# A change to a kernel

A Trainium2 kernel in raw Bass. Each change is traced through the code before it is run; then its result is given, and at the end why.

## The inputs

From the reference program:

~~~python
kernel_name = 'mk_gnn_resnorm_d2_gnn_r32_5ffcd7'
_drawn_inputs = setup_inputs
def setup_inputs(seed: int=0):
    np.random.seed(seed)
    _w = jnp.asarray
    def _rec_inputs():
        import jax
        import jax.numpy as jnp
        _gk = jax.random.key(seed)
        x = -0.000202 + 1 * jax.random.normal(jax.random.fold_in(_gk, 1), (3125, 128), jnp.float32)
        _s = jax.random.randint(jax.random.fold_in(_gk, 2), (50000,), 0, 3125, jnp.int32)
        _d = jax.random.randint(jax.random.fold_in(_gk, 3), (50000,), 0, 3125, jnp.int32)
        _loop = jnp.arange(3125, dtype=jnp.int32)
        src = jnp.concatenate([_s, _d, _loop])
        dst = jnp.concatenate([_d, _s, _loop])
        _o = jnp.argsort(dst, stable=True)
        src = src[_o]
        dst = dst[_o]
        return (x, src, dst)
    x, src, dst = _rec_inputs()
    def _L0_gnn_setup():
        import jax, jax.numpy as jnp
        import numpy as np
        K = 3
        ALPHA = 0.5
        key = jax.random.key(seed)
        k1, k2, k3, k4 = jax.random.split(key, 4)
        N, E, D_IN, D_OUT = (50000, 20000, 128, 128)
        h = jax.random.normal(k1, (N, D_IN), dtype=jnp.float32)
        W = jax.random.normal(k2, (D_OUT, D_IN), dtype=jnp.float32) * (1.0 / np.sqrt(D_IN))
        src = jax.random.randint(k3, (E,), 0, N, dtype=jnp.int64)
        dst = jax.random.randint(k4, (E,), 0, N, dtype=jnp.int64)
        return {'h': h, 'W': W, 'src': src, 'dst': dst}
    _L0_gnn_all = _L0_gnn_setup()
    _L0_gnn_in = {k: v for k, v in _L0_gnn_all.items() if k in ('W',)}
    del _L0_gnn_all
    def _L1_gnn_setup():
        import jax, jax.numpy as jnp
        import numpy as np
        N_NODES = 50000
        N_EDGES = 25000
        H = 128
        LN_EPS = 1e-05
        key = jax.random.key(seed)
        ks = jax.random.split(key, 8)
        x = jax.random.normal(ks[0], (N_NODES, H), dtype=jnp.float32)
        edge_index = jax.random.randint(ks[1], (2, N_EDGES), 0, N_NODES, dtype=jnp.int64)
        W1 = jax.random.normal(ks[2], (2 * H, H), dtype=jnp.float32) * 0.02
        b1 = jnp.zeros((H,), dtype=jnp.float32)
        W2 = jax.random.normal(ks[3], (H, 1), dtype=jnp.float32) * 0.02
        b2 = jnp.zeros((1,), dtype=jnp.float32)
        gamma = jnp.ones((H,), dtype=jnp.float32)
        beta = jnp.zeros((H,), dtype=jnp.float32)
        return {'x': x, 'edge_index': edge_index, 'W1': W1, 'b1': b1, 'W2': W2, 'b2': b2, 'gamma': gamma, 'beta': beta}
    _L1_gnn_all = _L1_gnn_setup()
    _L1_gnn_in = {k: v for k, v in _L1_gnn_all.items() if k in ('W1', 'b1', 'W2', 'b2', 'gamma', 'beta')}
    del _L1_gnn_all
    return {'x': x, 'src': src, 'dst': dst, 'L0_gnn_W': _L0_gnn_in['W'], 'L1_gnn_W1': _L1_gnn_in['W1'], 'L1_gnn_b1': _L1_gnn_in['b1'], 'L1_gnn_W2': _L1_gnn_in['W2'], 'L1_gnn_b2': _L1_gnn_in['b2'], 'L1_gnn_gamma': _L1_gnn_in['gamma'], 'L1_gnn_beta': _L1_gnn_in['beta']}
def setup_inputs(seed=0):
    import zlib
    import numpy as np
    out = dict(_drawn_inputs(seed))
    spreads = {'L1_gnn_b1': (0.0, 0.8), 'L1_gnn_gamma': (1.0, 0.2), 'L1_gnn_beta': (0.0, 0.1)}
    factors = {'L1_gnn_W1': 5.882, 'L1_gnn_W2': 5.657}
    for name, (base, spread) in spreads.items():
        noise = np.random.default_rng([zlib.crc32(name.encode()), seed]).standard_normal(out[name].shape)
        drawn = base * np.exp(spread * noise) if base else spread * noise
        out[name] = jnp.asarray(drawn.astype(out[name].dtype))
    for name, factor in factors.items():
        out[name] = (out[name] * factor).astype(out[name].dtype)
    return out
~~~

## The kernel

This version passes the check below. Parts that the changes do not touch are left out, as marked.

~~~python
import concourse.bass as bass
from concourse import mybir
from contextlib import ExitStack
def gnn_kernel(nc, x, src, dst, w0, w1, b1, w2, b2, gamma, beta, out):
    f32, i32 = mybir.dt.float32, mybir.dt.int32
    f16, f8 = mybir.dt.float16, mybir.dt.float8e4
    ALU, ACT = mybir.AluOpType, mybir.ActivationFunctionType
    ET = mybir.EngineType
    P = 128
    N, D = x.shape
    E = src.shape[0]
    NB = -(-N // P)
    NPAD = NB * P
    JW = 20
    CODES = NB * JW
    TPB = 4
    BPS = 4
    TPS = TPB * BPS
    BE = TPB * P
    SB = -(-E // (TPS * P))
    T = SB * TPS
    NBAT = SB * BPS
    TILES = -(-E // P)
    BATCHES = -(-TILES // TPB)
    TB = -(-T // P)
    QR = P // BPS
# ... lines 27 to 35 left out
    GT = 2 * TPB
    OFF_MAX = JW - TW
    KW = 4
    AWAY = 128.0
    MW = NB * TW
# ... lines 41 to 49 stand in the diff
    G_FIRST = 12
    HD = P // 2
    BUCKETS = NB + 1
# ... lines 53 to 58 stand in the diff
    TOTAL = UNITS * DENSE
    STEPS = TOTAL + LEAD + 3
    assert BUCKETS % 2 == 0 and UNITS >= 13 and BATCHES_POOLED <= STEPS - 3 - RAMP and UNITS * 8 <= P
# ... lines 62 to 70 left out
        return sum(b is not None for b in batch_at[0:max(s + 1, 0)])
# ... lines 72 to 86 left out
        return next((hs for hs in range(HALF_BLOCKS) if sorted_at(hs) + lag == s), None)
# ... lines 88 to 95 left out
    with ctx:
        def sb(name, shape, dt):
            return ctx.enter_context(nc.sbuf_tensor(name, shape, dt))
        def sem(name):
            return ctx.enter_context(nc.semaphore(name))
        bank = [ctx.enter_context(nc.psum_tensor(f"bank{i}", [P, 512], f32)) for i in range(8)]
        src_table = nc.dram_tensor("src_table", (NPAD, 2 * D), f32, kind="Internal").ap()
# ... lines 103 to 109 stand in the diff
        hx = hx_words[:, 0:NB * D].rearrange("p (b k) -> p b k", k=D)
        ys_words = sb("ys", [P, max(NB * D, 2 * TB * P)], f32)
# ... lines 112 to 117 left out
        region = sb("region", [P, max(NB * NPAD // 4, 2 * TPS * 2 * D + 8192)], f32)
        count = region[:, 0:NB * NPAD // 4].bitcast(f8).rearrange("p (h d) -> p h d", h=NB)
        count_bytes = region[:, 0:NB * NPAD // 4].bitcast(u8).rearrange("p (h d) -> p h d", h=NB)
        def carve(block, taken, sizes, dt=f32):
            words = 1
            for n in sizes:
                words *= n
            words = words // 2 if dt == f16 else words
            view = block[:, taken[0]:taken[0] + words]
            taken[0] += words
            view = view.bitcast(dt) if dt != f32 else view
            if len(sizes) == 1:
                return view
            if len(sizes) == 2:
                return view.rearrange("p (a b) -> p a b", b=sizes[1])
            return view.rearrange("p (a b c) -> p a b c", b=sizes[1], c=sizes[2])
        aggT = sb("aggT", [P, max(NPAD, TB * P)], f32)
        taken = [0]
        G = carve(region, taken, [2 * TPS, 4 * D], f16)
# ... lines 137 to 143 stand in the diff
        slots_here = [carve(region, taken, [8 * P], f16) for _ in range(3)]
        hot = [carve(region, taken, [2, HD, 2], f16) for _ in range(2)]
        hot_weights = [carve(region, taken, [4, HD, 2], f16) for _ in range(3)]
        hot_end = taken[0]
        y_rows = [carve(region, taken, [2, 4 * D], f16) for _ in range(4)]
# ... lines 149 to 152 left out
        q_pair = [carve(region, taken, [2, D], f16) for _ in range(2)]
# ... lines 154 to 157 left out
        taken = [reused]
# ... lines 159 to 164 left out
        taken = [0]
# ... lines 166 to 182 left out
        scaled_high = carve(u1_words, [3 * T + NBAT], [NBAT])
        code = sb("code", [P, T], f16)
# ... lines 185 to 190 stand in the diff
        basebc = sb("basebc", [P, NBAT], f32)
        base = {k: sb(f"base{k}", [1, NBAT + 4], i32) for k in (0, 4)}
        rowid = sb("rowid", [P, SB], f32)
        step_f = sb("step_f", [P, NBAT], f32)
        one = sb("one", [P, 1], f32)
        iota = sb("iota", [P, 512], f16)
        twice = sb("twice", [P, MW, 2], f16)
        ident = sb("ident", [P, P], f32)
        ones = sb("ones", [1, P], f32)
        place = sb("place", [P, 1], f32)
# ... lines 201 to 210 left out
        stage = sb("stage", [P, GT * MW + 2 * GT * P + 2 * NB * KW], f32)
        one_hots = ((stage, 0), (stage, stage_words), (aggT, TB * P), (hx_words, 0), (hx_words, stage_words))
        M, L, K = [], [], []
        for block, first in one_hots:
# ... lines 215 to 220 left out
        taken = [0]
# ... lines 222 to 225 left out
        key_hot = [carve(stage, taken, [NB + 1, REACH], f16) for _ in range(2)]
        running = carve(stage, taken, [NB + 1, REACH], f16)
        G_last = carve(stage, sorted_end, [TPS - G_FIRST, 4 * D], f16)
# ... lines 229 to 237 stand in the diff
        dst_here = [carve(stage, taken, [REACH], f16) for _ in range(2)]
        place_here = carve(stage, taken, [REACH], f16)
        half_ids = carve(stage, taken, [HALF_BLOCKS])
        landed = carve(stage, taken, [1])
        landed_marks = carve(stage, taken, [DENSE * UNITS * 4], f16)
        starts_f = carve(stage, taken, [HALF_BLOCKS])
        starts = carve(stage, taken, [HALF_BLOCKS], i32)
        assert taken[0] <= stage.shape[1]
# ... lines 246 to 252 stand in the diff
        key_of = carve(ys_words, taken, [T])
        dst_of = carve(ys_words, taken, [T], f16)
        src_of = carve(ys_words, taken, [T], f16)
        assert taken[0] <= NB * D
        taken = [0]
# ... lines 258 to 262 left out
        taken = [0]
# ... lines 264 to 304 left out
        verdict_sums = sb("verdict_sums", [P, 3], f32)
        flag_f = sb("flag_f", [1, 3], f32)
# ... lines 307 to 336 left out
        hop_psum = sem("hop_psum")
# ... lines 338 to 352 left out
        y_split = sem("y_split")
        pq_split = sem("pq_split")
        high_part = sem("high_part")
        p_tabled = [sem(f"p_tabled{i}") for i in range(2)]
        q_tabled = [sem(f"q_tabled{i}") for i in range(2)]
# ... lines 358 to 360 left out
        ohT_ready = sem("ohT_ready")
        s_psum = sem("s_psum")
# ... lines 363 to 378 left out
        sort_set = sem("sort_set")
# ... lines 380 to 382 left out
        q_loaded = [sem(f"q_loaded{i}") for i in range(2)]
# ... lines 384 to 390 left out
        slots_copied = sem("slots_copied")
        slots_stored = sem("slots_stored")
        slots_loaded = [sem(f"slots_loaded{i}") for i in range(3)]
# ... lines 394 to 396 left out
        turned_ready = sem("turned_ready")
        pair_psum = sem("pair_psum")
# ... lines 399 to 401 left out
        parts_copied = sem("parts_copied")
# ... lines 403 to 406 left out
        flag_ready = sem("flag_ready")
# ... lines 408 to 424 left out
        chain = {n: sem(f"chain_{n}") for n in (
            "prep", "hop0", "hop1", "hop2", "norm", "verdict", "last", "s_set", "s_edges", "s_nodes", "s_last",
            "keys", "rows", "sort")}
        block = ctx.enter_context(nc.Block())
        def chained(eng, name, before, length):
            done = [0]
            def link(ins=None):
                if ins is None:
                    assert done[0] == length, (name, done[0])
                    return
                done[0] += 1
                ins.then_inc(chain[name], 1)
                eng.wait_ge(chain[name], before + done[0])
            return link
        def load_four(engine, table, n, most):
            _, vals = nc.values_load_multi_w_load_instructions(
                table[0:1, bass.ds(n * BPS, BPS)], engines=[engine], min_val=0, max_val=most,
                skip_runtime_bounds_check_because="targets lie in 0..N-1, padding is N, places are clamped")
            return vals
        def load_row(engine, table, first, most, size):
            _, vals = nc.values_load_multi_w_load_instructions(
# ... lines 446 to 448 left out
        def in_pairs(eng, body, first, end, peeled=1):
# ... lines 450 to 511 left out
        def _(sp):
            whole, full = E // (P * P), (E % (P * P)) // P
            at = whole * P * P
            sp.wait_ge(pads_set, 2)
            for a, ap in enumerate((src, dst)):
# ... lines 517 to 522 left out
                if E % P:
                    sp.dma_start(rows[full:full + 1, a, whole, 0:E % P],
                                 ap[at + full * P:E].rearrange("(p i) -> p i", p=1)).then_inc(idx_loaded, 16)
# ... lines 526 to 529 left out
            sp.dma_start(xs[0:N - whole * P, whole, :], x[whole * P:N, :]).then_inc(x_loaded, 16)
            sp.dma_start(w0s[:, :], w0).then_inc(w_loaded, 16)
            sp.dma_start(w1s[:, :, :], w1.rearrange("(a k) j -> k a j", a=2)).then_inc(w_loaded, 16)
            for i, a in enumerate((b1, w2.rearrange("k o -> (k o)"), gamma, beta)):
                sp.dma_start(vec[:, i, :], a.rearrange("(o k) -> o k", o=1).broadcast_to([P, D]))\
                  .then_inc(w_loaded, 16)
# ... lines 536 to 549 stand in the diff
                    sp.wait_ge(y_split, c + 1)
                    sp.dma_start(src_split[c * P:(c + 1) * P, 2 * D:4 * D], y_table[:, c, :]).then_inc(y_tabled[p], 16)
                if c < 2:
                    return
                sp.wait_ge(pq_split, c - 1)
                sp.dma_start(src_split[(c - 2) * P:(c - 1) * P, 0:2 * D], p_table[:, c - 2, :]).then_inc(p_tabled[p], 16)
                sp.dma_start(tgt_split[(c - 2) * P:(c - 1) * P, :].rearrange("p (a k) -> p a k", a=2),
                             q16[p][:, :, :]).then_inc(q_tabled[p], 16)
            for s in range(2 * NB):
                hs = sort_of(s, 6)
# ... lines 560 to 611 stand in the diff
            for g, (b0, b_end) in enumerate(LAST_GROUPS):
                sp.wait_ge(res_ready, g + 1)
                whole = min(b_end, N // P)
# ... lines 615 to 622 left out
            with where_needed(sp):
# ... lines 624 to 627 left out
                sp.dma_start(xs[0:N - whole * P, whole, :], x[whole * P:N, :]).then_inc(x_loaded, 16)
# ... lines 629 to 631 left out
                def general_tables(b):
                    sp.wait_ge(s_rows_ready, b + 1)
                    hold(sp, b)
                    here = bass.ds(b * P, P)
                    sp.dma_start(src_table[here, 0:D], Ps[0][:, :]).then_inc(s_rows_tabled, 16)
                    sp.dma_start(src_table[here, D:2 * D], t1[0][:, :]).then_inc(s_rows_tabled, 16)
                    sp.dma_start(tgt_table[here, :], Qs[0][:, :]).then_inc(s_rows_tabled, 16)
                over_blocks(sp, general_tables)
                def general_store(b):
# ... lines 641 to 643 left out
                    sp.dma_start(out[bass.ds(b * P, size), :], res[0][0:size, 0, :]).then_inc(s_stored, 16)
# ... lines 645 to 647 left out
        def _(g):
            nc.gpsimd.memset(rows[:, 0, E // (P * P):TB, :], NPAD + P).then_inc(pads_set, 1)
            nc.gpsimd.memset(rows[:, 1, E // (P * P):TB, :], N).then_inc(pads_set, 1)
            nc.gpsimd.memset(xs[:, NB - 1, :], 0.0).then_inc(pads_set, 1)
            nc.gpsimd.memset(ident[:, :], 0.0).then_inc(consts_set, 1)
            nc.gpsimd.iota(iota[:, :], pattern=[[1, 512]], base=0, channel_multiplier=0,
                           allow_small_or_imprecise_dtypes=True)
# ... lines 655 to 660 stand in the diff
                           allow_small_or_imprecise_dtypes=True)
            nc.gpsimd.iota(first_targets[:, :], pattern=[[0, 1]], base=FIRST_BLOCK * P, channel_multiplier=HD,
                           allow_small_or_imprecise_dtypes=True)
            g.wait_ge(consts_set, 1)
            nc.gpsimd.affine_select(out=ident[:, :], in_=ident[:, :], compare_op=ALU.not_equal, fill=1.0,
                                    base=0, pattern=[[-1, P]], channel_multiplier=1).then_inc(consts_set, 1)
# ... lines 667 to 669 left out
            nc.gpsimd.memset(count_bytes[:, :, N:NPAD], 0).then_inc(pads_cleared, 1)
# ... lines 671 to 678 left out
            link(nc.gpsimd.affine_select(out=fold[:, 0:P], in_=fold[:, 0:P], compare_op=ALU.is_gt, fill=0.0,
                                         base=0, pattern=[[1, P]], channel_multiplier=-1))
            link(nc.gpsimd.tensor_copy(earlier[:, :], fold[:, 0:P]))
            nc.gpsimd.tensor_copy(ident16[:, :], ident[:, :]).then_inc(ident16_set, 1)
            def sort_keys(hs):
# ... lines 684 to 686 left out
                at = g.value_load(starts[0:1, hs:hs + 1], min_val=0, max_val=T - REACH)
                here = bass.ds(at, REACH)
                if hs >= 2:
                    g.wait_ge(loads_ready, hs - 1)
                    g.wait_ge(chain["sort"], 4 * (hs - 2) + 1)
# ... lines 692 to 696 left out
            def sort_loads(hs):
                g.wait_ge(keyed, hs + 1)
                g.wait_ge(chain["sort"], 4 * hs + 1)
                if hs >= 2:
                    g.wait_ge(slots_psum, hs - 1)
                for i, load in enumerate((dst_here, src_here)):
                    z = nc.gpsimd.tensor_tensor(loads[hs % 2][:, i, :, :], key_hot[hs % 2][:, :, :],
# ... lines 704 to 710 stand in the diff
                    nc.gpsimd.memset(widest[:, NBAT - 1:NBAT], float(JW - 1))
                    link(nc.gpsimd.tensor_scalar(widest[:, 0:NBAT - 1], step_f[:, 1:NBAT], float(JW - 1), None, ALU.min))
# ... lines 713 to 740 left out
            def sort_ahead(first, end):
                for hs in range(first, end):
                    if hs >= 2:
                        sort_loads(hs - 2)
                    if hs < HALF_BLOCKS:
                        sort_keys(hs)
                    if 3 <= hs < 12:
# ... lines 748 to 763 stand in the diff
                if c < NB:
# ... lines 765 to 768 left out
                    nc.gpsimd.tensor_tensor(y_table[:, c, D:2 * D], blk(ys, c), y_table[:, c, 0:D], ALU.subtract)\
                      .then_inc(y_split, 1)
# ... lines 771 to 775 left out
                if b >= 2:
                    g.wait_ge(q_tabled[p], 8 * (b - p))
# ... lines 778 to 782 left out
                nc.gpsimd.tensor_tensor(q16[p][:, 1, :], Qs[p][:, :], q16[p][:, 0, :], ALU.subtract)\
                  .then_inc(pq_split, 1)
            for c in range(NB + 2):
                split(c, c % 2)
                for hs in range(ahead, HALF_BLOCKS + 2):
# ... lines 788 to 794 stand in the diff
                g.wait_ge(y_tabled[p], 16 * ((NB + 1 - p) // 2))
            def gather(n):
                g.wait_ge(inow_ready, n + 1)
                if n == 2:
                    g.wait_ge(hop_psum, 3 * NB)
# ... lines 800 to 844 left out
        def _(dve):
# ... lines 846 to 1060 left out
            def sort_places(hs):
                if hs:
                    dve.wait_ge(slots_psum, hs)
                nc.vector.tensor_tensor(
                    place_hot[:, :, :, :], twice[:, 1:P + 1, :].unsqueeze(1).broadcast_to([P, REACH // 2, P, 2]),
                    place_here[:, :].rearrange("p (a t) -> p a t", t=2).unsqueeze(2)
                    .broadcast_to([P, REACH // 2, P, 2]), ALU.is_equal).then_inc(placed, 1)
            def judge_input(s):
                AX = mybir.AxisListType
                half, left = NB // 2, N - (NB - 1) * P
                if s == 0:
# ... lines 1072 to 1078 stand in the diff
                                            apply_absolute_value=True)
                if s == 2:
                    nc.vector.tensor_reduce(largest[:, half:NB - 1], xs[:, half:NB - 1, :], AX.X, ALU.max,
# ... lines 1082 to 1111 left out
            def hop0(c, p):
                norms, features = not (is_static(c) and c >= NB), not (is_static(c) and c == 0)
                here, last = bass.ds(c, 1), bass.ds(c - 1, 1)
# ... lines 1115 to 1207 left out
            nc.vector.tensor_scalar_min(idx[:, :], idxf[:, :], float(NPAD - 1)).then_inc(idx_ready, 1)
            for q in range(BPS):
                nc.vector.tensor_scalar(rowid[q * QR:(q + 1) * QR, :], basebc[q * QR:(q + 1) * QR, q:NBAT:BPS],
# ... lines 1211 to 1217 stand in the diff
                dve.wait_ge(batch_high, b + 1)
                nc.vector.scalar_tensor_tensor(
                    out=relu_low[BATCH][b % 2][:, :], in0=bank[b % 2][:, :], scalar=0.0, in1=relu_high[BATCH][b % 2][:, :],
                    op0=ALU.max, op1=ALU.subtract).then_inc(batch_low, 1)
            def split_weights(s):
                dve.wait_ge(w_ready, scored_steps(s))
                here = slice(columns_at(s)[0] // 2, columns_at(s)[1] // 2)
                nc.vector.tensor_tensor(
                    weight_parts[s % 2][:, here, 1, :], weights[s % 2][:, :].rearrange("p (a t) -> p a t", t=2)[:, here, :],
                    weight_parts[s % 2][:, here, 0, :], ALU.subtract).then_inc(weights_split, 1)
                dve.wait_ge(weights_split, scored_steps(s))
            def spread_weights(s, b):
# ... lines 1230 to 1232 left out
                nc.vector.tensor_tensor(
# ... lines 1234 to 1236 left out
                    weight_parts[s % 2][:, 0:TPB // 2, :, :].unsqueeze(3).broadcast_to([P, TPB // 2, 2, JW, 2]), ALU.mult).then_inc(ohw_ready, 1)
            def add_sums(b, q, first_target):
# ... lines 1239 to 1243 left out
                at = aggT[:, bass.ds(first_target, JW)]
                nc.vector.tensor_tensor(at, bank[2][:, 0:JW], at, ALU.add).then_inc(agg_added, 1)
            def targets(n, p):
                dve.wait_ge(win_loaded[p], 16 * BPS * (n - p) + 32 * BPS)
                if n >= 2:
                    dve.wait_ge(s_psum, (n - 1) * BPS)
                nc.vector.tensor_scalar(ohT[p][:, :], dstb[p][:, :], rowid[:, n:n + 1], None,
                                        ALU.is_equal).then_inc(ohT_ready, 1)
                if n >= 2:
                    dve.wait_ge(ohw_ready, (n - 1) * BPS)
                nc.vector.tensor_tensor(
                    ohJ[p][:, :, :, :], twice[:, 0:JW, :].unsqueeze(1).broadcast_to([P, TPS // 2, JW, 2]),
                    jT[:, n * TPS:(n + 1) * TPS].rearrange("p (a t) -> p a t", t=2).unsqueeze(2)
# ... lines 1257 to 1270 stand in the diff
                    dve.wait_ge(hot_weighed, u - 1)
                nc.vector.tensor_tensor(
                    hot[u % 2][:, :, :, :], marks[:, :, :, :],
                    slots[:, i * UNITS + m, :, :].unsqueeze(2).broadcast_to([P, 2, HD, 2]),
                    ALU.is_equal).then_inc(hot_ready, 1)
# ... lines 1276 to 1280 left out
            def weigh_pair(s, u):
# ... lines 1282 to 1284 left out
                nc.vector.tensor_tensor(
# ... lines 1286 to 1288 left out
                    ALU.mult).then_inc(hot_weighed, 1)
            def take_block(i):
                dve.wait_ge(parts_folded, i + 1)
                dve.wait_ge(agg_psum, batches_summed(FOLD_STEP + i * UNITS))
                nc.vector.tensor_tensor(att[:, i, :], bank[2][:, P:2 * P], ys[:, FIRST_BLOCK + i, :], ALU.add)\
                    .then_inc(att_taken, 1)
            def attend(s, b, after, first):
# ... lines 1296 to 1309 left out
                if s and (batch_at[s - 1] is not None or unit_at(s - 1) is not None):
                    split_weights(s - 1)
                    if batch_at[s - 1] is not None:
# ... lines 1313 to 1321 stand in the diff
                    b0, b_end = GROUPS[i]
                    nc.vector.tensor_tensor(y_beta[:, b0:b_end, :], ys[:, b0:b_end, :],
# ... lines 1324 to 1328 left out
            def judge_landed():
                link = chained(dve, "verdict", 0, 7)
                AX = mybir.AxisListType
                left = N - (NB - 1) * P
                link(nc.vector.scalar_tensor_tensor(
                    out=landed_marks[:, :], in0=slots[:, :, :, :].rearrange("p m i t -> p (m i t)"), scalar=0.5,
                    in1=units[:, 0:1].broadcast_to([P, DENSE * UNITS * 4]), op0=ALU.is_gt, op1=ALU.mult,
                    accum_out=landed[:, 0:1]))
                nc.vector.tensor_reduce(verdict[:, 1:2], indeg[:, :], AX.X, ALU.add)
                nc.vector.tensor_reduce(excess[:, 2:3], indeg[:, :], AX.X, ALU.max)
                nc.vector.tensor_reduce(excess[:, 1:2], indeg[:, 0:NB - 1], AX.X, ALU.min, negate=True)
                nc.vector.tensor_scalar(excess[0:left, 5:6], indeg[0:left, NB - 1:NB], -1.0, 1.0, ALU.mult, ALU.add)
                link(nc.vector.tensor_reduce(verdict[:, 3:4], indeg[:, FIRST_BLOCK:NB], AX.X, ALU.add))
                nc.vector.tensor_scalar(excess[:, 1:2], excess[:, 1:2], 1.0, None, ALU.add)
                nc.vector.tensor_scalar(excess[:, 3:4], excess[:, 3:4], X_MAX, None, ALU.subtract)
                nc.vector.tensor_scalar(excess[:, 4:5], excess[:, 4:5], X_MIN, None, ALU.add)
                nc.vector.tensor_scalar(excess[:, 7:8], excess[:, 7:8], W2_MAX, None, ALU.subtract)
                link(nc.vector.tensor_scalar(excess[:, 2:3], excess[:, 2:3], DEGREE_LIMIT, None, ALU.subtract))
                link(nc.vector.tensor_reduce(verdict[:, 0:1], excess[:, :], AX.X, ALU.max))
                link(nc.vector.tensor_scalar(verdict[:, 0:1], verdict[:, 0:1], 0.0, None, ALU.is_gt))
                link(nc.vector.tensor_tensor(verdict_sums[:, 2:3], landed[:, 0:1], verdict[:, 3:4], ALU.subtract))
                link(nc.vector.tensor_copy(verdict_sums[:, 0:2], verdict[:, 0:2]))
# ... lines 1351 to 1363 stand in the diff
                after = None if s == 0 or batch_at[s - 1] is None else batch_at[s - 1] + 1
                if after is not None and after % BPS == 0:
                    first = load_four(ET.DVE, base[4], after // BPS, N)
# ... lines 1367 to 1380 left out
            def scales(rnd, g, m):
# ... lines 1382 to 1385 left out
                nc.vector.scalar_tensor_tensor(
                    out=fms[rnd][g % 2][:, 0:m], in0=fmv[rnd][g % 2][:, 0:m, 0], scalar=-1.0,
                    in1=frs[rnd][g % 2][:, 0:m], op0=ALU.mult, op1=ALU.mult).then_inc(fscale_ready[rnd], 1)
# ... lines 1389 to 1421 left out
        def _(pe):
# ... lines 1423 to 1452 left out
            at = [None]
# ... lines 1454 to 1536 left out
            def turn_slots(hs, s):
# ... lines 1538 to 1542 left out
                here = slice(64 * t, 64 * t + BUCKETS)
# ... lines 1544 to 1589 left out
            def scored(n, p, q):
# ... lines 1591 to 1605 left out
                z.then_inc(s_psum, 1)
# ... lines 1607 to 1626 left out
            def sums(n, q, taken):
# ... lines 1628 to 1633 stand in the diff
                    pe.wait_ge(att_taken, taken)
# ... lines 1635 to 1641 left out
            def source_block(u, i):
                at, m = divmod(u, UNITS)
                h = m + UNITS * i
                return h if h < NB else FIRST_BLOCK + at
# ... lines 1646 to 1654 stand in the diff
                for a in range(2):
                    h = source_block(u, a)
# ... lines 1657 to 1664 left out
                z.then_inc(pair_psum, 1)
# ... lines 1666 to 1673 left out
            def sum_pair(u):
                at, m = divmod(u, UNITS)
                pe.wait_ge(hot_weighed, u + 1)
                pe.wait_ge(rows_copied, 2 * u + 2)
                if m == 0 and at:
# ... lines 1679 to 1697 stand in the diff
                if b is not None:
                    scored(b // BPS, b // BPS % 2, b % BPS)
                if 0 <= u < TOTAL:
                    fetch_pair(u)
# ... lines 1702 to 1709 stand in the diff
                    pe.wait_ge(agg_added, batches_summed(s - 1))
# ... lines 1711 to 1719 stand in the diff
            pe.wait_ge(agg_added, BATCHES_POOLED)
            fold_parts(DENSE - 1)
            pe.wait_ge(agg_added, BATCHES_POOLED)
            pe.wait_ge(att_taken, DENSE)
# ... lines 1724 to 1730 left out
            with where_needed(pe):
                for k in PASSES:
                    if k:
                        pe.wait_ge(s_drained, k)
                    else:
                        pe.wait_ge(chain["s_set"], 2)
# ... lines 1737 to 1767 left out
        def _(act):
# ... lines 1769 to 1790 left out
            for nth, to, extra in ((3, key_of, None), (4, dst_of, one)):
                for h, (k0, k1) in enumerate(HALVES):
# ... lines 1793 to 1796 left out
                    else:
                        z = nc.scalar.activation(to[:, k0 * P:end], bank[6 + h][:, 0:end - k0 * P], ACT.Identity,
                                                 bias=extra[:, 0:1])
# ... lines 1800 to 1803 left out
            def to_count(n):
                first = load_four(ET.Activation, base[0], n, N)
# ... lines 1806 to 1816 left out
            for n, (b0, b_end) in enumerate(GROUPS):
                act.wait_ge(scaled, n + 1)
                nc.scalar.copy(U[0][:, b0:b_end, 0:D], hx[:, b0:b_end, :]).then_inc(upper_ready, 1)
# ... lines 1820 to 1822 left out
            def first_sums(b, p):
                act.wait_ge(hop_psum, b + 1)
# ... lines 1825 to 1828 left out
                nc.scalar.copy(indeg[:, bass.ds(b, 1)], bank[p][:, 2 * D:2 * D + 1])
                nc.scalar.sqrt(irt[:, bass.ds(b, 1)], bank[p][:, 2 * D:2 * D + 1]).then_inc(inroot_ready, 1)
# ... lines 1831 to 1838 stand in the diff
                nc.scalar.copy(slots[:, i * UNITS:(i + 1) * UNITS, :, t],
                               bank[5 if s < 2 * NB else 3][:, 0:BUCKETS].rearrange("p (i m) -> p m i", i=2))\
# ... lines 1841 to 1853 left out
            def node(c, p):
                if not (is_static(c) and c < 2):
# ... lines 1856 to 1859 left out
                    nc.scalar.copy(yT[:, :], bank[7][:, 0:P]).then_inc(yT_ready, 1)
# ... lines 1861 to 1891 left out
            def pair_relu(u):
                act.wait_ge(pair_psum, u + 1)
# ... lines 1894 to 1897 left out
            def sigmoids(s):
# ... lines 1899 to 1903 left out
                first, end = columns_at(s)
                nc.scalar.activation(weights[s % 2][:, first:end], bank[6][:, first:end], ACT.Sigmoid, bias=b2s[:, 0:1])
                nc.scalar.activation(weight_parts[s % 2][:, first // 2:end // 2, 0, :],
                                     bank[6][:, first:end].rearrange("p (a t) -> p a t", t=2), ACT.Sigmoid,
                                     bias=b2s[:, 0:1]).then_inc(w_ready, 1)
            def copy_rows(u):
                for a in range(2):
# ... lines 1911 to 1913 left out
                    nc.scalar.copy(y_rows[u % 4][:, a, :], bank[3 + a][:, :]).then_inc(rows_copied, 1)
            def copy_parts(i):
# ... lines 1916 to 1922 stand in the diff
                if i is not None:
# ... lines 1924 to 1932 left out
            def deviation(rnd, g, m):
# ... lines 1934 to 1936 left out
                nc.scalar.activation(fsd[rnd][g % 2][:, 0:m], fmv[rnd][g % 2][:, 0:m, 1], ACT.Sqrt,
                                     bias=eps[:, 0:1]).then_inc(fdev_ready[rnd], 1)
            def normalise(rnd, g, m, to, source, done):
                act.wait_ge(fscale_ready[rnd], g + 1)
                for i in range(m):
                    z = nc.scalar.activation(to[:, i, :], source[:, i, :], ACT.Identity,
                                             bias=fms[rnd][g % 2][:, i:i + 1], scale=frs[rnd][g % 2][:, i:i + 1])
# ... lines 1944 to 1994 left out
~~~

## The check

Each version is built for the chip and then run in the instruction-level simulator with its race detector on. The run must end, and the outputs must be finite and agree with the reference within bounds. A version can fail by a data race, a semaphore race, a deadlock, NaN or inf, wrong values, a read of memory that it has not written, or a refusal by the build. The simulator fills memory that was never written with NaN and refuses most reads of bytes that still belong to an earlier tile. The race detector takes semaphore waits and drains, with what follows from them, as order. Queue order serves between TensorE's matmuls and transposes, except in the row-tile case below; on another engine it does not order a compute instruction's write after an earlier compute instruction's read, whatever the distance. It also counts as data races, when nothing orders them, two engines on one PSUM bank and 32-partition quadrant, reads included; two matmuls from different row tiles of one tiling mode into one bank and quadrant; and two Pool instructions in which different Q7 cores both read or both write the same 16 partitions, the cores being counted from each operand's start partition. A wait on an engine's compute instruction covers its earlier compute instructions. Most reads of SBUF or PSUM bytes last written under another tensor's name are refused, padding included.

## Change 1, to the kernel above

~~~diff
--- before.py
+++ after.py
@@ -41,9 +41,9 @@
     NG = BATCHES * TPB // GT
     DEEP = 5
     MOVED = TPB - 1
-    POOLED = 25
+    POOLED = 21
     BATCHES_POOLED = POOLED * BPS
-    FIRST_BLOCK = 12
+    FIRST_BLOCK = 10
     DENSE = NB - FIRST_BLOCK
     LISTS = 4
     RING = 3
@@ -53,6 +53,7 @@
     UNITS = BUCKETS // 2
     REACH = 20
     HALF_BLOCKS = 2 * DENSE
+    STORED = 16 * 8
     APART = 1024.0
     LEAD = 3
     RAMP = 12
@@ -103,7 +104,7 @@
         tgt_table = nc.dram_tensor("tgt_table", (NPAD, D), f32, kind="Internal").ap()
         src_split = nc.dram_tensor("src_split", (NPAD, 4 * D), f16, kind="Internal").ap()
         tgt_split = nc.dram_tensor("tgt_split", (NPAD, 2 * D), f16, kind="Internal").ap()
-        slot_rows = nc.dram_tensor("slot_rows", (DENSE, UNITS, 8 * P), f16, kind="Internal").ap()
+        slot_rows = nc.dram_tensor("slot_rows", (DENSE, UNITS, 2, 8 * P), f16, kind="Internal").ap()
         xs_words = sb("xs", [P, NB * D], f32)
         xs = xs_words[:, :].rearrange("p (b k) -> p b k", k=D)
         hx_words = sb("hx", [P, max(NB * D, 3 * TB * P)], f32)
@@ -137,7 +138,7 @@
         G_first = carve(u0_words, [0], [G_FIRST, 4 * D], f16)
         dstb = [carve(region, taken, [BE], i32) for _ in range(2)]
         ohT = [carve(region, taken, [BE], f16) for _ in range(2)]
-        qwin = [carve(region, taken, [2 * D], f16) for _ in range(2)]
+        qwin = [sb(f"qwin{i}", [P, 2 * D], f16) for i in range(2)]
         ohJ = [carve(region, taken, [TPS // 2, JW, 2], f16) for _ in range(2)]
         reused = taken[0]
         turned_hot = [carve(region, taken, [8 * P], f16) for _ in range(3)]
@@ -185,6 +186,8 @@
         low = sb("low", [P, T], f16)
         high = sb("high", [P, T], f16)
         pass_on = sb("pass_on", [P, NBAT], f16)
+        upper_targets = sb("upper_targets", [P, P], f16)
+        half_offset = sb("half_offset", [P, 1], f32)
         places = sb("places", [1, NBAT * MOVED], i32)
         jT = sb("jT", [P, T], f32)
         idx = sb("idx", [P, T], i32)
@@ -229,9 +232,9 @@
         assert sorted_end[0] <= taken[0]
         slots = carve(stage, taken, [DENSE * UNITS, 2, 2], f16)
         earlier = carve(stage, taken, [P], f16)
-        att_parts = carve(stage, taken, [4 * D])
-        fold = carve(stage, taken, [3 * HD])
-        row_no = carve(stage, taken, [2])
+        att_parts = carve(stage, taken, [2, 2, HD])
+        fold = carve(stage, taken, [P])
+        row_no = carve(stage, taken, [1])
         units = carve(stage, taken, [2], f16)
         key_here = [carve(stage, taken, [REACH], f16) for _ in range(2)]
         src_here = [carve(stage, taken, [REACH], f16) for _ in range(2)]
@@ -246,7 +249,8 @@
         taken = [0]
         loads = [carve(aggT, taken, [2, NB + 1, REACH], f16) for _ in range(2)]
         place_hot = carve(aggT, taken, [REACH // 2, P, 2], f16)
-        turned_slots = [carve(aggT, taken, [P], f16) for _ in range(DENSE)]
+        turned_slots = [carve(aggT, taken, [P], f16) for _ in range(DENSE - 2)]
+        turned_slots += [sb(f"turned{i}", [P, P], f16) for i in range(2)]
         assert taken[0] <= NPAD
         KEYS_FROM = NB - -(-2 * T // D)
         taken = [KEYS_FROM * D]
@@ -536,14 +540,40 @@
             sp.dma_start(w2_column[:, 0:1], w2).then_inc(w_loaded, 16)
             sp.dma_start(b2s[:, :], b2.rearrange("(o k) -> o k", o=1).broadcast_to([P, 1]))\
               .then_inc(w_loaded, 16)
+            def targets_of(i):
+                here = (FIRST_BLOCK + i) * P
+                if i >= 2:
+                    sp.wait_ge(pair_psum, (i - 1) * UNITS)
+                for half in range(2):
+                    sp.dma_start(q_pair[i % 2][half * HD:(half + 1) * HD, :, :],
+                                 tgt_split[here:here + P, half * D:(half + 1) * D]
+                                 .rearrange("(a r) k -> r a k", a=2)).then_inc(q_loaded[i % 2], 16)
+            def load_slots(u):
+                i, m = divmod(u, UNITS)
+                if u >= 3:
+                    sp.wait_ge(turned_ready, u - 2)
+                for h in range(2):
+                    sp.dma_start(slots_here[u % 3][h * HD:(h + 1) * HD, :],
+                                 slot_rows[i, m:m + 1, h, :].broadcast_to([HD, 8 * P])).then_inc(slots_loaded[u % 3], 16)
+            def first_loads():
+                sp.wait_ge(hop_psum, 3 * NB)
+                sp.wait_ge(q_tabled[FIRST_BLOCK % 2], 16 * (FIRST_BLOCK // 2 + 1))
+                sp.wait_ge(slots_stored, STORED * HALF_BLOCKS)
+                load_slots(0)
+                targets_of(0)
+                load_slots(1)
+                load_slots(2)
             def store_slots(hs):
                 i, t = divmod(hs, 2)
                 sp.wait_ge(slots_copied, hs + 1)
-                for a in range(2):
-                    for k in range(2):
-                        first = 64 * t + (2 * (1 - a) + k) * UNITS
-                        at = ((2 * a + k) * 2 + t) * P
-                        sp.dma_start(slot_rows[i, :, at:at + P], turned_slots[i][first:first + UNITS, :])\
+                for k in range(2):
+                    first, at = 64 * t + (2 + k) * UNITS, (2 * k + t) * P
+                    for h in range(2):
+                        sp.dma_start(slot_rows[i, :, h, at:at + P], turned_slots[i][first:first + UNITS, :])\
+                          .then_inc(slots_stored, 16)
+                    first, at = 64 * t + k * UNITS, (4 + 2 * k + t) * P
+                    for h, lists in enumerate((turned_slots[i], upper_targets)):
+                        sp.dma_start(slot_rows[i, :, h, at:at + P], lists[first:first + UNITS, :])\
                           .then_inc(slots_stored, 16)
             def tables(c, p):
                 if c < NB:
@@ -560,52 +590,36 @@
                 if hs is not None:
                     store_slots(hs)
             for c in range(NB + 2):
+                if c == NB + 1:
+                    first_loads()
                 tables(c, c % 2)
                 hs = sort_of(2 * NB + c, 6)
                 if hs is not None:
                     store_slots(hs)
             for p in range(2):
                 sp.wait_ge(q_tabled[p], 16 * ((NB + 1 - p) // 2))
-            sp.wait_ge(hop_psum, 3 * NB)
-            def window(n, p):
-                if n >= 2:
-                    sp.wait_ge(ohT_ready, n - 1)
-                    sp.wait_ge(s_psum, (n - 1) * BPS)
-                first = load_four(ET.SP, base[0], n, N)
-                for q in range(BPS):
-                    sp.dma_start(qwin[p][q * QR:(q + 1) * QR, :], tgt_split[bass.ds(first[q], QR), :])\
+            window_first = [None]
+            def window_half(n, p, half):
+                if half == 0:
+                    if n >= 2:
+                        sp.wait_ge(ohT_ready, n - 1)
+                        sp.wait_ge(s_psum, (n - 1) * BPS)
+                    window_first[0] = load_four(ET.SP, base[0], n, N)
+                for q in range(half * BPS // 2, (half + 1) * BPS // 2):
+                    sp.dma_start(qwin[p][q * QR:(q + 1) * QR, :], tgt_split[bass.ds(window_first[0][q], QR), :])\
                       .then_inc(win_loaded[p], 16)
-                for q in range(BPS):
                     at = n * (BPS * BE) + q * BE
                     sp.dma_start(dstb[p][q * QR:(q + 1) * QR, :],
                                  dst[at:at + BE].rearrange("(o e) -> o e", o=1)
                                  .broadcast_to([QR, BE])).then_inc(win_loaded[p], 16)
-            def targets_of(i):
-                here = (FIRST_BLOCK + i) * P
-                if i >= 2:
-                    sp.wait_ge(pair_psum, (i - 1) * UNITS)
-                for half in range(2):
-                    sp.dma_start(q_pair[i % 2][half * HD:(half + 1) * HD, :, :],
-                                 tgt_split[here:here + P, half * D:(half + 1) * D]
-                                 .rearrange("(a r) k -> r a k", a=2)).then_inc(q_loaded[i % 2], 16)
-            def load_slots(u):
-                i, m = divmod(u, UNITS)
-                if u >= 3:
-                    sp.wait_ge(turned_ready, u - 2)
-                sp.dma_start(slots_here[u % 3][:, :], slot_rows[i, m:m + 1, :].broadcast_to([P, 8 * P]))\
-                  .then_inc(slots_loaded[u % 3], 16)
-            targets_of(0)
-            sp.wait_ge(slots_stored, 64 * HALF_BLOCKS)
-            load_slots(0)
             for s in range(STEPS):
                 b = batch_at[s]
-                if s + 1 < TOTAL:
+                if 2 < s + 1 < TOTAL:
                     load_slots(s + 1)
-                if s == 1:
-                    window(0, 0)
-                    window(1, 1)
-                if b is not None and b % BPS == 0 and 2 <= b // BPS + 1 < POOLED:
-                    window(b // BPS + 1, (b // BPS + 1) % 2)
+                if 2 <= s < 6:
+                    window_half((s - 2) // 2, (s - 2) // 2, s % 2)
+                if b is not None and b % BPS < 2 and 2 <= b // BPS + 1 < POOLED:
+                    window_half(b // BPS + 1, (b // BPS + 1) % 2, b % BPS)
                 i = due(s, UNITS - 7, UNITS, DENSE - 1)
                 if i is not None:
                     targets_of(i + 1)
@@ -655,6 +669,7 @@
             nc.gpsimd.memset(ones[:, :], 1.0)
             nc.gpsimd.memset(eps[:, :], LN_EPS)
             nc.gpsimd.memset(one[:, :], 1.0)
+            nc.gpsimd.memset(half_offset[:, :], float(HD))
             nc.gpsimd.iota(twice[:, :, :], pattern=[[1, MW], [0, 2]], base=0, channel_multiplier=0,
                            allow_small_or_imprecise_dtypes=True)
             nc.gpsimd.iota(place[:, :], pattern=[[0, 1]], base=0, channel_multiplier=1,
@@ -704,7 +719,7 @@
                                                 load[hs % 2][:, :].unsqueeze(1).broadcast_to([P, NB + 1, REACH]), ALU.mult)
                 z.then_inc(loads_ready, 1)
             def judge(part):
-                link = chained(g, "keys", 6 + 2 * part, 2)
+                link = chained(g, "keys", 5 + 2 * part, 2)
                 if part == 0:
                     nc.gpsimd.tensor_scalar(excess[:, 6:7], basebc[:, BATCHES_POOLED:BATCHES_POOLED + 1], -1.0,
                                             float(FIRST_BLOCK * P), ALU.mult, ALU.add)
@@ -748,16 +763,10 @@
                         judge(hs - 3)
             ahead = next(hs for hs in range(HALF_BLOCKS) if sorted_at(hs) >= 2 * NB + 7)
             sort_ahead(0, 1)
-            link = chained(g, "keys", 5, 1)
-            nc.gpsimd.memset(fold[:, 0:HD], 0.0)
-            nc.gpsimd.tensor_tensor(fold[:, HD:2 * HD], ident[:, 0:HD], ident[:, HD:P], ALU.add)
-            nc.gpsimd.memset(fold[:, 2 * HD:3 * HD], 0.0)
             nc.gpsimd.iota(marks[:, :, :, :], pattern=[[0, 2], [1, HD], [0, 2]], base=1, channel_multiplier=0,
                            allow_small_or_imprecise_dtypes=True)
             nc.gpsimd.memset(units[:, :], 1.0)
-            nc.gpsimd.tensor_scalar(row_no[:, 0:1], place[:, :], 1.0, None, ALU.add)
-            link(nc.gpsimd.tensor_scalar(row_no[:, 1:2], place[:, :], float(HD), -float(HD), ALU.is_ge, ALU.mult))
-            nc.gpsimd.tensor_tensor(row_no[:, 1:2], row_no[:, 1:2], row_no[:, 0:1], ALU.add).then_inc(sort_set, 1)
+            nc.gpsimd.tensor_scalar(row_no[:, :], place[:, :], 1.0, None, ALU.add).then_inc(sort_set, 1)
             sort_ahead(1, ahead)
             split_at = [0]
             def split(c, p):
@@ -788,7 +797,7 @@
                     if sorted_at(hs) == 2 * NB + 7 + c - 2:
                         sort_ahead(hs, hs + 1)
             g.wait_ge(slots_psum, HALF_BLOCKS)
-            g.wait_ge(slots_stored, 64 * HALF_BLOCKS)
+            g.wait_ge(slots_stored, STORED * HALF_BLOCKS)
             nc.gpsimd.memset(aggT[:, 0:NPAD], 0.0).then_inc(sums_zeroed, 1)
             for p in range(2):
                 g.wait_ge(p_tabled[p], 16 * ((NB + 1 - p) // 2))
@@ -1072,7 +1081,7 @@
                     nc.vector.memset(largest[:, NB - 1:NB], 1.0)
                     nc.vector.memset(excess[:, 5:6], 0.0)
                 if s == 48:
-                    dve.wait_ge(chain["keys"], 6 + 18)
+                    dve.wait_ge(chain["keys"], 5 + 18)
                     nc.vector.tensor_reduce(excess[:, 0:1], worst[:, :], AX.X, ALU.max)
                 if s == 1:
                     nc.vector.tensor_reduce(largest[:, 0:half], xs[:, 0:half, :], AX.X, ALU.max,
@@ -1211,7 +1220,6 @@
                                         place[q * QR:(q + 1) * QR, 0:1], float(-q * QR), ALU.add, ALU.add)
             for c in range(NB + 3):
                 hop2(c, c % 2)
-            dve.wait_ge(pq_split, NB)
             dve.wait_ge(slots_ready, HALF_BLOCKS)
             dve.wait_ge(sort_set, 1)
             def batch_rest(b):
@@ -1257,14 +1265,11 @@
                     .broadcast_to([P, TPS // 2, JW, 2]),
                     ALU.is_equal)
             def turn_pair(u):
-                dve.wait_ge(slots_loaded[u % 3], 16 * (u // 3 + 1))
+                dve.wait_ge(slots_loaded[u % 3], 32 * (u // 3 + 1))
                 if u >= 3:
                     dve.wait_ge(rows_psum, 2 * (u - 2))
-                for a in range(2):
-                    z = nc.vector.tensor_scalar(turned_hot[u % 3][:, a * 4 * P:(a + 1) * 4 * P],
-                                                slots_here[u % 3][:, a * 4 * P:(a + 1) * 4 * P],
-                                                row_no[:, a:a + 1], None, ALU.is_equal)
-                z.then_inc(turned_ready, 1)
+                nc.vector.tensor_scalar(turned_hot[u % 3][:, :], slots_here[u % 3][:, :], row_no[:, 0:1], None,
+                                        ALU.is_equal).then_inc(turned_ready, 1)
             def mark_pair(u):
                 i, m = divmod(u, UNITS)
                 if u >= 2:
@@ -1313,9 +1318,7 @@
                         spread_weights(s - 1, batch_at[s - 1])
                     if unit_at(s - 1) is not None:
                         weigh_pair(s - 1, u - 1)
-                if s == 0:
-                    judge_landed()
-                if s == 4:
+                if s == 8:
                     raise_flag()
                 i = due(s, 20, 2, len(GROUPS))
                 if i is not None:
@@ -1351,13 +1354,14 @@
             def raise_flag():
                 link = chained(dve, "verdict", 7, 4)
                 dve.wait_ge(verdict_psum, 1)
-                nc.vector.tensor_copy(flag_f[:, 0:1], bank[7][0:1, 0:1])
-                nc.vector.tensor_scalar(flag_f[:, 1:2], bank[7][0:1, 1:2], float(E), None, ALU.not_equal)
-                link(nc.vector.tensor_scalar(flag_f[:, 2:3], bank[7][0:1, 2:3], 0.0, None, ALU.not_equal))
+                nc.vector.tensor_copy(flag_f[:, 0:1], bank[2][0:1, 0:1])
+                nc.vector.tensor_scalar(flag_f[:, 1:2], bank[2][0:1, 1:2], float(E), None, ALU.not_equal)
+                link(nc.vector.tensor_scalar(flag_f[:, 2:3], bank[2][0:1, 2:3], 0.0, None, ALU.not_equal))
                 link(nc.vector.tensor_tensor(flag_f[:, 0:1], flag_f[:, 0:1], flag_f[:, 1:2], ALU.add))
                 link(nc.vector.tensor_tensor(flag_f[:, 0:1], flag_f[:, 0:1], flag_f[:, 2:3], ALU.add))
                 link(nc.vector.tensor_scalar_min(flag_f[:, 0:1], flag_f[:, 0:1], 1.0))
                 nc.vector.tensor_copy(flag[:, :], flag_f[:, 0:1]).then_inc(flag_ready, 1)
+            judge_landed()
             first = None
             for s in range(STEPS):
                 b = batch_at[s]
@@ -1628,6 +1632,8 @@
                 b = n * BPS + q
                 m = tiles_of(b)
                 pe.wait_ge(ohw_ready, b + 1)
+                if b == 0:
+                    pe.wait_ge(flag_ready, 1)
                 if b:
                     pe.wait_ge(agg_added, b)
                 if taken:
@@ -1646,9 +1652,11 @@
             def fetch_pair(u):
                 at = u // UNITS
                 pe.wait_ge(turned_ready, u + 1)
+                if at == 0:
+                    latest = max(source_block(u, 0), source_block(u, 1))
+                    pe.wait_ge(y_split, latest + 1)
+                    pe.wait_ge(pq_split, latest + 1)
                 if u % UNITS == 0:
-                    pe.wait_ge(y_split, NB)
-                    pe.wait_ge(pq_split, NB)
                     pe.wait_ge(q_loaded[at % 2], 32 * (at // 2 + 1))
                 if u:
                     pe.wait_ge(pair_low, u)
@@ -1679,19 +1687,19 @@
                     pe.wait_ge(parts_copied, at)
                 for i in range(2):
                     for t in range(2):
-                        z = nc.tensor.matmul(
-                            bank[7][:, t * 2 * D:(t + 1) * 2 * D],
-                            hot_weights[u % 3][:, 2 * i:2 * i + 2, :, t].rearrange("p a r -> p (a r)"),
-                            y_rows[u % 4][:, i, t * 2 * D:(t + 1) * 2 * D],
-                            start=m + i + t == 0, stop=m == UNITS - 1 and i + t == 2, skip_group_check=True)
+                        for y_half in range(2):
+                            z = nc.tensor.matmul(
+                                bank[7][:, t * P:t * P + (2 - y_half) * HD],
+                                y_rows[u % 4][:, i, (2 * t + y_half) * D:(2 * t + y_half + 1) * D],
+                                hot_weights[u % 3][:, 2 * i:2 * i + 2 - y_half, :, t],
+                                start=m + i + t + y_half == 0, stop=m == UNITS - 1 and i + t + y_half == 3,
+                                skip_group_check=True)
                 z.then_inc(bucket_summed, 1)
             def fold_parts(i):
                 pe.wait_ge(parts_copied, i + 1)
-                for half in range(2):
-                    for a in range(2):
-                        z = nc.tensor.matmul(bank[2][:, P:2 * P], fold[:, (1 - half) * HD:(1 - half) * HD + P],
-                                             att_parts[:, (2 * half + a) * D:(2 * half + a + 1) * D],
-                                             start=half + a == 0, stop=half + a == 2)
+                for part in range(2):
+                    z = nc.tensor.matmul(bank[2][:, P:2 * P], att_parts[:, part, :, :].rearrange("p t r -> p (t r)"), ident[:, :],
+                                         start=part == 0, stop=part == 1)
                 z.then_inc(parts_folded, 1)
             for s, b in enumerate(batch_at):
                 u = s - LEAD
@@ -1702,8 +1710,6 @@
                 if s:
                     add_features(s - 1)
                 if 0 <= u - 3 < TOTAL:
-                    if u == 3:
-                        pe.wait_ge(flag_ready, 1)
                     sum_pair(u - 3)
                 i = due(s, FOLD_STEP, UNITS, DENSE - 1)
                 if i is not None:
@@ -1711,9 +1717,9 @@
                     fold_parts(i)
                 if b is not None and b >= 3:
                     sums((b - 3) // BPS, (b - 3) % BPS, blocks_folded(s - 1))
-                if s == 2:
+                if s == 6:
                     pe.wait_ge(chain["verdict"], 7)
-                    nc.tensor.matmul(bank[7][0:1, 0:3], one[:, :], verdict_sums[:, :], start=True, stop=True)\
+                    nc.tensor.matmul(bank[2][0:1, 0:3], one[:, :], verdict_sums[:, :], start=True, stop=True)\
                       .then_inc(verdict_psum, 1)
             for b in range(BATCHES_POOLED - 3, BATCHES_POOLED):
                 sums(b // BPS, b % BPS, DENSE - 1)
@@ -1831,8 +1837,13 @@
             def copy_lists(hs, s):
                 i, t = divmod(hs, 2)
                 act.wait_ge(slots_psum, hs + 1)
-                nc.scalar.copy(turned_slots[i][64 * t:64 * t + 2 * BUCKETS, :],
-                               bank[7 if s < 2 * NB else 3][0:2 * BUCKETS, 0:P]).then_inc(slots_copied, 1)
+                here = bank[7 if s < 2 * NB else 3]
+                if hs:
+                    act.wait_ge(slots_stored, STORED * hs)
+                nc.scalar.activation(upper_targets[64 * t:64 * t + BUCKETS, :], here[0:BUCKETS, 0:P], ACT.Identity,
+                                     bias=half_offset[0:BUCKETS, 0:1])
+                nc.scalar.copy(turned_slots[i][64 * t:64 * t + 2 * BUCKETS, :], here[0:2 * BUCKETS, 0:P])\
+                  .then_inc(slots_copied, 1)
             def copy_slots(hs, s):
                 i, t = divmod(hs, 2)
                 act.wait_ge(slots_turned, hs + 1)
@@ -1916,7 +1927,8 @@
                 act.wait_ge(bucket_summed, (i + 1) * UNITS)
                 if i:
                     act.wait_ge(parts_folded, i)
-                nc.scalar.copy(att_parts[:, :], bank[7][:, :]).then_inc(parts_copied, 1)
+                nc.scalar.copy(att_parts[:, :, :, :], bank[7][:, 0:2 * P].rearrange("p (t a r) -> p a t r", t=2, a=2))\
+                  .then_inc(parts_copied, 1)
             for s, b in enumerate(batch_at):
                 u = s - LEAD
                 i = due(s, FOLD_STEP - 1, UNITS, DENSE - 1)
~~~

### Trace

1. Hunks in order.
 - POOLED 21, FIRST_BLOCK 10, so DENSE = 15 and HALF_BLOCKS = 30. STORED = 128.
 - slot_rows gains a half axis.
 - qwin moves to its own tensors. New tensors: upper_targets, half_offset, two turned tiles.
 - att_parts, fold and row_no shrink.
 - SP: first_loads runs at c == NB+1, store_slots issues eight DMAs, window splits into halves.
 - Pool: half_offset memset, "keys" chain one shorter, row_no is one column.
 - DVE: pq_split wait removed, turn_pair is one instruction, judge_landed precedes the loop, raise_flag moves to s == 8 and reads bank 2.
 - PE: flag wait moves to sums b == 0, fetch_pair waits per block, sum_pair operands swap, fold_parts uses ident, verdict goes to bank 2 at s == 6.
 - ACT: copy_lists also writes upper_targets; copy_parts reorders.

2. Constants. N = 3125, NB = 25, BUCKETS = 26, UNITS = 13, TOTAL = 195, STEPS = 201. BATCHES_POOLED = 84 ≤ 201-3-12 = 186, and UNITS*8 = 104. Edges below target 1280 number about 42240; 84 batches hold 43008. The margin of 768 is several standard deviations (about 155), and a miss would only raise the fallback flag.

3. Space. aggT: loads 2*520, place_hot 1280, 13 lists of 64 words, total 3152 ≤ 3200. Stage: slots and landed_marks grow 52 words each and small items about 12, while att_parts loses 256 and fold 64, so it shrinks. New tensors add under 2 KiB per partition; the full total cannot be formed from the print. `fold` is still used only as `fold[:, 0:P]`, which fits 128.

4. Does the new target encoding match? Partition r compared r+1 and partition 64+r compared r+1 for targets; row_no is now p+1 for both. The h = 1 rows load upper_targets = value+64, and partition 64+r holds 64+r+1. An empty slot, if zero, becomes 64, which no partition of 65..128 holds. Source lists go unchanged to both halves. Values to 128 are exact in fp16. The order ((2+k) lists first, then targets at 4+2k+t) equals the old one.

5. store_slots: per k, two source stores and two target stores, eight in all, 128 increments. `slots_stored >= STORED*hs` in copy_lists is met only by all earlier stores, since store hs needs slots_copied hs+1. So upper_targets is not overwritten while being read. Rows 64t to 64t+25 are written and the same rows are read. half_offset is a Pool memset; ACT waits slots_psum, whose matmuls follow loads_ready from Pool, so it is ordered.

6. Can that ACT wait close a cycle? SP stores hs-1 at `sort_of(s, 6)`, after tables(c), which needs y_split from blocks ACT helps make. If ACT copied hs several steps before SP's place for hs-1, ACT would wait on its own later work. The lag of copy_lists and sorted_at are left out, so no cycle is shown. The same holds for first_loads at c = 26: it needs all 30 stores, so the last one must fall at c ≤ 25. That depends on hidden sorted_at. Both remain open risks, not findings.

7. first_loads semaphores. `q_tabled[0] >= 96` means six even blocks, through block 10. Could block 12's DMA fill the count? Pool's split of block 12 waits `q_tabled[p], 8*(b-p)` = 96 before writing q16, so that DMA is issued afterwards. Closed.
 Does slots_here or q_pair overwrite live data? count fills all 20000 words of region until hop_psum reaches 75, so q16 and the tables cannot sit in region; first_loads waits for 75.

8. Slot ring. Loads 0, 1, 2 come first; at s = 2 `2 < s+1` loads 3 after turned_ready 1. turn_pair waits 32*(u//3+1), two DMAs of 16 each, and the next load of a ring place follows its turn. At s = 194 the condition stops. Closed.

9. Windows. s = 2, 3 load n = 0 and s = 4, 5 load n = 1; each n gives 8*16 = 128, which equals `16*BPS*(n-p)+32*BPS` at n = 0, and 256 at n = 2. Half 1 follows half 0's waits on SP. window_first would only be replaced early if b = 4 came before s = 6; batch_at is left out, though RAMP = 12 speaks against it.

10. Keys chain. The removed link shortens 6 to 5; judge uses 5+2*part for nine parts, ending at 23, and DVE waits 5+18 = 23. row_no, marks and units precede sort_set, which DVE awaits before judge_landed.

11. sum_pair. First matmul: y high [slots, 128] against two weight lists gives [128, 128] at t*128; the second adds y low times weight high in 64 columns, dropping only low*low. The Trainium skill's PSUM page states that a first_mm matmul clears its whole bank on the written quadrants and that later flagless writes overwrite clear bits; only m+i+t+y_half == 0 has start, so t = 1 columns start cleanly. The moving operand is two-level against a flat output, 128 elements each; the printed lines show no rule against it.
 copy_parts: (t a r) to a t r; fold_parts uses each part [D, t r] as stationary with ident, yielding [target, D], and adds both. The target order t*64+r is right. bank 7 and att_parts reuse are held by parts_copied and parts_folded.

12. Verdict in bank 2. PE issues at s = 6 after chain verdict 7; DVE reads at s = 8. The first pooled write there waits flag_ready. The first fold comes after sum_pair(12), whose hot_weighed increment follows the flag on DVE. bank 7's first sum at s = 6 waits hot_weighed and rows_copied, which cover earlier DVE and ACT reads. If batch 3 came at s ≤ 6, sums(0) would block the verdict; RAMP makes that unlikely.

13. Removed pq_split waits. fetch_pair(0) needs blocks 0 and 13 and waits 14; u = 11 waits 25; u = 12 reads 12 and 10. Later rounds inherit 25. y_beta at s ≥ 20 follows turn_pair's rows_psum wait, which is past u = 11. The old wait also covered ACT's evacuations of the last blocks; whether one of them shares bank 3 or 4 is in left-out lines. turned_ready does cover DVE's whole hop2 and, through slots_stored, ACT's list copies.

14. Weighing: the counts, encoding and algebra all agree. Open points are the schedule of steps 6 and 9 and the bank tail of step 13, where hidden lines decide. The riskiest new access is upper_targets rewritten by ACT, closed by `act.wait_ge(slots_stored, STORED * hs)`. The forecast is a pass, with deadlock from that same wait as the chief alternative.

Verdict before the run: it passes the check (chance of passing: 64 in 100).

### Result

The version passed the check. It also gave the right result on a Trainium2 chip.

## Why change 1 passed

A near version failed with a semaphore race:

~~~text
SemaphoreRace: Activation (I-26427) waits for semaphore $204 slots_stored >= 128, which can be met by SP (I-71) (incremented it to 16), SP (I-72) (incremented it to 32), SP (I-73) (incremented it to 48), SP (I-74) (incremented it to 64), SP (I-75) (incremented it to 80), SP (I-76) (incremented it to 96), SP (I-77) (incremented it to 112), SP (I-78) (incremented it to 128) and also by SP (I-80) (incremented it to 144), SP (I-81) (incremented it to 160), SP (I-82) (incremented it to 176), SP (I-83) (incremented it to 192), SP (I-84) (incremented it to 208), SP (I-85) (incremented it to 224), SP (I-86) (incremented it to 240), SP (I-87) (incremented it to 256): on hardware the wait may pass aft [cut]
~~~

From that version to this one:

~~~diff
--- before.py
+++ after.py
@@ -1839,6 +1839,6 @@
                 act.wait_ge(slots_psum, hs + 1)
                 here = bank[7 if s < 2 * NB else 3]
-                if hs >= 2:
-                    act.wait_ge(slots_stored, STORED * (hs - 1))
+                if hs:
+                    act.wait_ge(slots_stored, STORED * hs)
                 nc.scalar.activation(upper_targets[64 * t:64 * t + BUCKETS, :], here[0:BUCKETS, 0:P], ACT.Identity,
                                      bias=half_offset[0:BUCKETS, 0:1])
~~~

`upper_targets` is one tile that ACT rewrites for every half block, in rows `64 * t` onward, while SP's DMAs read those rows out to `slot_rows`. The easiest break is its reuse.

`store_slots` issues eight DMAs per half block, all counting on `slots_stored`, 16 each, so `STORED = 16 * 8`. In the near version ACT skipped the wait for `hs` 0 and 1, and at `hs = 2` asked for 128. By then `slots_copied` had let SP issue the stores of both half blocks. The message shows it: 128 can be reached by I-71 to I-78, or with help from I-80 to I-87. Store 0 may then still be reading rows that ACT overwrites.

The rule comes from the message, and the Trainium skill's DMA page agrees: DMAs in flight that share a semaphore can fill a count before the earlier one has finished.

This version waits `STORED * hs` whenever `hs` is nonzero. Store `hs` cannot be issued before `slots_copied` reaches `hs + 1`, and ACT raises it only after this wait. At that point only `hs` stores, 128 increments each, can exist, so the threshold is their full sum and only their completion meets it. The same holds for the wait in `first_loads`: 30 half blocks, 3840 in all.

The trace in hindsight. Step 5 decided it: `STORED*hs` is the sum of all earlier stores, because store `hs` needs `slots_copied` at `hs + 1`, so no later increment can help. That is the distinction on which the near version failed.



Steps 6, 9 and 13 rested on left-out lines: `sorted_at`, `batch_at` and ACT's evacuations. The pass settles that the stricter wait closes no cycle, that the last store comes before `first_loads`, and that the checker finds no bank conflict after the removed `pq_split` wait. The chip run gave the right result.

To carry over. When a DMA source buffer is rewritten under one counting semaphore, check that every increment which can have been issued by then is needed for the threshold or is ordered after those that are; a wait for the store before last lets the last store's increments stand in when nothing orders them after its own.
